# A change to a kernel

A Trainium2 kernel in Tile. Each change is traced through the code before it is run; then its result is given, and at the end why.

## The inputs

The reference program's inputs, by name, type and shape:

~~~text
x: float32 [2708, 128]
adj: float32 [2708, 2708]
L0_gnn_W: float32 [128, 128]
L0_gnn_b: float32 [128]
L1_gnn_W: float32 [128, 128]
L1_gnn_a: float32 [1, 256]
L2_gnn_weight: float32 [128, 128]
L2_gnn_bias: float32 [128]
L3_gnn_node_weight: float32 [256, 128]
L3_gnn_node_bias: float32 [128]
L3_gnn_edge_weight: float32 [128, 128]
L3_gnn_edge_bias: float32 [128]
~~~

## The kernel

This version passes the check below. Parts that the changes do not touch are left out, as marked.

~~~python
from contextlib import ExitStack
import concourse.bass as bass
import concourse.tile as tile
from concourse import mybir
from concourse.masks import make_identity
from concourse._compat import with_exitstack
F32 = mybir.dt.float32
BF16 = mybir.dt.bfloat16
I32 = mybir.dt.int32
AF = mybir.ActivationFunctionType
ALU = mybir.AluOpType
AX = mybir.AxisListType
N = 2708
F = 128
P = 128
NT = (N + P - 1) // P
NP = NT * P
BW = 512
NB = (N + BW - 1) // BW
RES = 4
HALF = N // 2
SB = 18
NF = (N + SB - 1) // SB
NFE = NF + 1
CAP = 126
DSTEP = CAP // SB
GM = 26
BIG = 3.0e38
RC_MAX = 10.0
MAXNORM = 1.0 - 0.004
MIN_NORM = 1e-15
MIN_NORM2 = 1e-30
LN_EPS = 1e-5
def rows(t):
    return min(P, N - t * P)
def width(b):
    return min(BW, N - b * BW)
def tiles(b):
    return range(b * (BW // P), min(NT, (b + 1) * (BW // P)))
@with_exitstack
def kernel_body(
    ctx: ExitStack,
    tc: tile.TileContext,
    xT: bass.AP,
# ... lines 45 to 57 left out
):
    nc = tc.nc
    const = ctx.enter_context(tc.tile_pool(name="const", bufs=1))
    res_pool = ctx.enter_context(tc.tile_pool(name="res", bufs=1))
    big = ctx.enter_context(tc.tile_pool(name="big", bufs=1))
    blk = ctx.enter_context(tc.tile_pool(name="blk", bufs=2))
    col = ctx.enter_context(tc.tile_pool(name="col", bufs=1))
    psum = ctx.enter_context(tc.tile_pool(name="psum", bufs=1, space=bass.MemoryType.PSUM))
    ident = const.tile([P, P], F32, tag="ident", name="ident")
    make_identity(nc, ident)
    ones = const.tile([P, P], F32, tag="ones", name="ones")
# ... lines 69 to 92 left out
    unit0 = iota("unit0", 2, 0, -1, 1)
    nc.gpsimd.tensor_scalar(unit0, unit0, 0.0, None, op0=ALU.is_equal)
# ... lines 95 to 115 left out
    w2T_s = load_const(w2T, [P, F], "w2T_s")
    b2_s = load_const(b2.partition_broadcast(P), [P, F], "b2_s")
    w3_s = const.tile([P, 3 * F], F32, tag="w3_s", name="w3_s")
# ... lines 119 to 121 left out
    b3n_s = load_const(b3n.partition_broadcast(P), [P, F], "b3n_s")
    b3e_s = load_const(b3e.partition_broadcast(P), [P, F], "b3e_s")
    def acc_tile(b, name):
        return psum.tile([P, BW], F32, tag=f"acc{b}", name=name)
    def ps_tile(name):
        return psum.tile([P, BW], F32, tag="ps", name=name, bufs=2)
    def big_tile(tag, name, node_major=True, bufs=1):
        shape = [P, NT, F] if node_major else [P, NP]
        return big.tile(shape, F32, tag=tag, name=name, bufs=bufs)
    def bslice(b):
        return slice(b * BW, b * BW + width(b))
    resident = {}
    def stream_pool():
        return tc.tile_pool(name="stream", bufs=3)
    def a_row(pool, k):
        if k in resident:
            return resident[k]
        if k < RES:
            t = res_pool.tile([P, N], F32, tag=f"res{k}", name=f"res{k}")
            resident[k] = t
        else:
            t = pool.tile([P, N], F32, tag="as", name=f"as{k}")
        nc.sync.dma_start(out=t[: rows(k), :], in_=adjT[k * P : k * P + rows(k), :])
        return t
    def column_sums(dst, sq, b, w_col):
        for t in tiles(b):
            o = t * P - b * BW
            nc.tensor.matmul(dst[:, t : t + 1], lhsT=sq[:, o : o + P], rhs=w_col, start=True, stop=True)
    def square_block(src, b, name):
        sq = blk.tile([P, BW], F32, tag="sq", name=name)
        w = width(b)
        if w % P:
            nc.gpsimd.memset(sq[:, w : len(tiles(b)) * P], 0.0)
        nc.scalar.activation(sq[:, :w], src, AF.Square)
        return sq
    def bcast_block(src, b, name):
        ps = ps_tile(name)
        for t in tiles(b):
            o = t * P - b * BW
            nc.tensor.transpose(ps[:, o : o + P], src[:, t : t + 1].to_broadcast([P, P]), ident)
        return ps
    def node_major_products(rhs, n, evict):
        per = BW // n
        for t0 in range(0, NT, per):
            m = min(per, NT - t0)
            ps = ps_tile(f"nm{t0}")
            for u in range(m):
                nc.tensor.matmul(
                    ps[:, u * n : (u + 1) * n],
                    lhsT=x[:, (t0 + u) * P : (t0 + u + 1) * P],
                    rhs=rhs,
                    start=True,
                    stop=True,
                )
            evict(t0, m, ps[:, : m * n].rearrange("p (u n) -> p u n", n=n))
    def layernorm(s, emit=None):
        st = acc_tile(0, "ln_st")
        for b in range(NB):
            w, cs = width(b), bslice(b)
            pm = ps_tile(f"mean{b}")
            nc.tensor.matmul(pm[:, :w], lhsT=mean_w, rhs=s[:, cs], start=True, stop=True)
            nc.vector.tensor_sub(s[:, cs], s[:, cs], pm[:, :w])
            sq = square_block(s[:, cs], b, f"lnsq{b}")
            column_sums(st, sq, b, mean_w[:, 0:1])
        rstd = col.tile([P, NT], F32, tag="rstd", name="rstd")
        root = nc.scalar.activation(rstd, st[:, :NT], AF.Sqrt, bias=eps_c)
        nc.vector.reciprocal(rstd, rstd)
        for b in range(NB):
            w, cs = width(b), bslice(b)
            pr = bcast_block(rstd, b, f"lnr{b}")
            nc.vector.tensor_mul(x[:, cs], s[:, cs], pr[:, :w])
            if emit is not None:
                emit(cs)
        return root
    def c_tile(name, n=NT):
        return col.tile([P, n], F32, tag=name, name=name)
    def clipped_norm(name, src, n=NT):
        t = c_tile(name, n)
        nc.vector.tensor_scalar(t, src, MIN_NORM2, None, op0=ALU.max)
        nc.scalar.activation(t, t, AF.Sqrt)
        return t
    def proj_scale(name, norm, n=NT):
        t = c_tile(name, n)
        nc.vector.tensor_scalar(t, norm, MAXNORM, None, op0=ALU.max)
        nc.vector.reciprocal(t, t)
        nc.vector.tensor_scalar(t, t, MAXNORM, None, op0=ALU.mult)
        return t
    def artanh(name, z0):
# ... lines 210 to 215 left out
        nc.scalar.activation(lg, lg, AF.Ln)
        w = c_tile(name + "w")
        nc.vector.tensor_mul(w, z, z)
        ser = c_tile(name + "s")
        nc.vector.tensor_scalar(ser, w, 1.0 / 19.0, None, op0=ALU.mult)
        for d in (17, 15, 13, 11, 9, 7, 5, 3):
            nc.vector.scalar_tensor_tensor(ser, ser, 1.0 / d, w, op0=ALU.add, op1=ALU.mult)
        nc.vector.scalar_tensor_tensor(ser, ser, 1.0, z, op0=ALU.add, op1=ALU.mult)
        nc.vector.scalar_tensor_tensor(ser, z, 0.3, ser, op0=ALU.is_lt, op1=ALU.mult)
        nc.vector.tensor_scalar(w, z, 0.3, 0.5, op0=ALU.is_ge, op1=ALU.mult)
        nc.vector.tensor_mul(lg, lg, w)
        nc.vector.tensor_add(ser, ser, lg)
        return ser
    def divided(name, a, b, n=NT):
        t = c_tile(name, n)
        nc.vector.reciprocal(t, b)
        nc.vector.tensor_mul(t, a, t)
        return t
    def multiplied(name, a, b, n=NT):
        t = c_tile(name, n)
        nc.vector.tensor_mul(t, a, b)
# ... lines 237 to 243 stand in the diff
            slices, uacc = {}, {}
            def leaky_exp(t):
                nc.vector.scalar_tensor_tensor(t, t, 0.01, t, op0=ALU.mult, op1=ALU.max)
                nc.scalar.activation(t, t, AF.Exp)
            def prepare(i):
                b, j = steps[i]
                w, jw = width(b), rows(j)
                if j == 0:
                    pr = ps_tile(f"rb{b}")
                    nc.tensor.matmul(
                        pr[:, :w], lhsT=w_row.to_broadcast([P, P]), rhs=x[:, bslice(b)], start=True, stop=True
                    )
                    rb[b] = lp.tile([P, BW], F32, tag="rb", name=f"rb{b}")
                    nc.scalar.copy(rb[b][:, :w], pr[:, :w])
                pc = ps_tile(f"pc{i}")
                nc.tensor.matmul(
                    pc[:, :jw], lhsT=w_col.to_broadcast([P, P]), rhs=x[:, j * P : j * P + jw], start=True, stop=True
                )
                d = lp.tile([P, NT, P], F32, tag="den", name=f"den{i}")
                for k in range(NT):
                    nc.scalar.activation(d[:, k, :jw], pc[:, :jw], AF.Identity, bias=rc[:, k, 1:2])
                leaky_exp(d[:, :, :jw])
                den[i] = d
                dt = lp.tile([P, BW], F32, tag="den_t", name=f"den_t{i}")
# ... lines 268 to 270 left out
            def numerator(i):
# ... lines 272 to 274 left out
                num = acc_tile(i % 4, f"num{i}")
# ... lines 276 to 281 left out
                            slices[k] = slp.tile([P, BW], F32, tag="sl", name=f"sl{b}_{k}")
# ... lines 283 to 288 left out
                att = lp.tile([P, BW], F32, tag="att", name=f"att{i}")
                inv = lp.tile([P, BW], F32, tag="inv", name=f"inv{i}")
# ... lines 291 to 298 left out
            def aggregate(i, att):
                b, j = steps[i]
                w, jw = width(b), rows(j)
                if j == 0:
                    uacc[b] = acc_tile(4 + b % 2, f"uacc{b}")
                nc.tensor.matmul(
                    uacc[b][:, :w], lhsT=xw[:jw, j, :], rhs=att[:jw, :w], start=(j == 0), stop=(j == NT - 1)
                )
                if j == NT - 1:
                    ut = lp.tile([P, BW], F32, tag="ut", name=f"ut{b}", bufs=1)
                    nc.vector.tensor_copy(ut[:, :w], uacc.pop(b)[:, :w])
                    pu = ps_tile(f"pu{b}")
                    for t in tiles(b):
                        o, kw = t * P - b * BW, rows(t)
                        nc.tensor.transpose(pu[:kw, o : o + P], ut[:, o : o + kw], ident)
                        nc.vector.tensor_copy(u_sb[:kw, t, :], pu[:kw, o : o + P])
            prepare(0)
            pending = None
            for i in range(len(steps)):
                if i + 1 < len(steps):
                    prepare(i + 1)
                att = numerator(i)
                if pending is not None:
# ... lines 322 to 327 stand in the diff
            at = a_row(sp, k)
            kw = rows(k)
            for b in range(NB):
                nc.tensor.matmul(
                    deg[b][0:1, : width(b)],
                    lhsT=ones[:kw, 0:1],
                    rhs=at[:kw, bslice(b)],
                    start=(k == 0),
                    stop=(k == NT - 1),
                )
            below = blk.tile([P, N], BF16, tag="below", name=f"below{k}", bufs=1)
            nc.scalar.activation(
                below[:kw, :], at[:kw, :], AF.Relu, scale=-1.0, accum_out=neg_sum[:kw, k : k + 1]
            )
        deg_row = big_tile("z1", "deg_row", node_major=False)
        nc.gpsimd.memset(deg_row[0:1, N:], 1.0)
        dps = ps_tile("dps")
        for b in range(NB):
            nc.vector.tensor_copy(deg_row[0:1, bslice(b)], deg[b][0:1, : width(b)])
            for t in tiles(b):
# ... lines 348 to 364 left out
        z = big_tile("z0", "z_l0")
# ... lines 366 to 370 left out
        acc = [acc_tile(b, f"a0_{b}") for b in range(NB)]
        for k in range(NT):
            at = a_row(sp, k)
            kw = rows(k)
            for b in range(NB):
                nc.tensor.matmul(
# ... lines 377 to 381 left out
                    skip_group_check=True,
                )
        for b in range(NB):
            for t in tiles(b):
                o, kw = t * P - b * BW, rows(t)
                nc.tensor.matmul(
# ... lines 388 to 392 left out
                    skip_group_check=True,
                )
        d_all = big_tile("z1", "d_all", node_major=False)
        s = big_tile("z2", "s0", node_major=False)
        for b in range(NB):
            w, cs = width(b), bslice(b)
# ... lines 399 to 408 left out
    w_col = w1ext[:, F : F + 1]
    w_row = w1ext[:, F + 1 : F + 2]
    xw = big_tile("z0", "xw")
    rc = col.tile([P, NT, 2], F32, tag="rc", name="rc")
    def evict_xw(t0, m, ps):
        nc.vector.tensor_copy(xw[:, t0 : t0 + m, :], ps[:, :, :F])
        nc.scalar.copy(rc[:, t0 : t0 + m, :], ps[:, :, F : F + 2])
    node_major_products(w1ext, F + 2, evict_xw)
    xw_d = tc.dram_tile([NP, F], F32, name="xw_d")
    nc.sync.dma_start(out=xw_d.rearrange("(t p) f -> p t f", p=P), in_=xw)
    r_c = c_tile("r_c")
    c_c = c_tile("c_c")
    for t, i in ((c_c, 0), (r_c, 1)):
        nc.vector.tensor_scalar(t, rc[:, :, i], RC_MAX, -RC_MAX, op0=ALU.min, op1=ALU.max)
    e1 = c_tile("e1")
    e2 = c_tile("e2")
    gj = c_tile("gj")
    nc.scalar.activation(e1, r_c, AF.Exp)
    nc.scalar.activation(e2, r_c, AF.Exp, scale=0.01)
    nc.scalar.activation(gj, c_c, AF.Exp, scale=0.99)
    negc = c_tile("negc")
    nc.vector.tensor_scalar(negc, c_c, -1.0, None, op0=ALU.mult)
    nc.vector.tensor_add(negc, negc, pad_big)
    r_b = big_tile("z2", "r_b", node_major=False)
    q_b = big_tile("z1", "q_b", node_major=False)
    for b in range(NB):
        w, cs = width(b), bslice(b)
        pr = bcast_block(r_c, b, f"rb{b}")
        nc.vector.tensor_copy(r_b[:, cs], pr[:, :w])
# ... lines 438 to 445 stand in the diff
        inval = gp.tile([P, GM], F32, tag="inval", name="inval")
        row_i = gp.tile([P, 2, GM], I32, tag="row_i", name="row_i")
        xw_i = gp.tile([P, GM], I32, tag="xw_i", name="xw_i")
        with tc.tile_pool(name="sort", bufs=1) as st_p:
            def srt(shape, name, dt=F32, bufs=1, tag=None):
                return st_p.tile(shape, dt, tag=tag or name, name=name, bufs=bufs)
            rank_ps = ps_tile("rank_ps")
            for t in range(NT):
                kw = rows(t)
                o = t * P
                cm = srt([P, NP], f"cm{t}", BF16, 2, "cm")
                dg = srt([P, P], f"dgc{t}", BF16, 2, "dgc")
                rk = r_c[:kw, t : t + 1]
                nc.gpsimd.memset(cm[:kw, N:], 0.0)
                if t:
                    nc.vector.tensor_scalar(cm[:kw, :o], r_b[:kw, :o], rk, None, op0=ALU.is_gt)
                if o + P < N:
                    nc.vector.tensor_scalar(
                        cm[:kw, o + P : N], r_b[:kw, o + P : N], rk, None, op0=ALU.is_ge
                    )
                nc.vector.scalar_tensor_tensor(
                    dg[:kw, :kw], r_b[:kw, o : o + kw], rk, upper[:kw, :kw], op0=ALU.is_ge, op1=ALU.mult
                )
                nc.vector.scalar_tensor_tensor(
                    cm[:kw, o : o + kw], r_b[:kw, o : o + kw], rk, dg[:kw, :kw], op0=ALU.is_gt, op1=ALU.max
                )
                for s in range(NT):
                    nc.tensor.matmul(
# ... lines 474 to 478 left out
                        skip_group_check=True,
# ... lines 480 to 574 left out
            pos = srt(grid, "pos")
# ... lines 576 to 604 left out
            jps = ps_tile("jps")
            for dst, sl, val in ((kps, qk, vk), (jps, mj, vj)):
                for t in range(NT):
                    oh = srt([P, P], f"ohs{t}", F32, 3, "ohs")
                    nc.vector.tensor_scalar(oh, iota_0, sl[:, t : t + 1], None, op0=ALU.is_equal)
                    nc.tensor.matmul(
                        dst[:, : 3 * GM],
# ... lines 612 to 614 left out
                        stop=(t == NT - 1),
                    )
            nc.vector.tensor_copy(ks, kps[:, : 3 * GM].rearrange("p (g n) -> p g n", n=3))
            nc.vector.tensor_copy(js, jps[:, : 3 * GM].rearrange("p (g n) -> p g n", n=3))
            for h in range(2):
                fi = srt([P, GM], f"fi{h}", F32, 2, "fi")
                nc.vector.tensor_scalar(fi, ks[:, :, 0], float(h), 0.0, op0=ALU.add, op1=ALU.max)
                nc.vector.tensor_scalar(row_i[:, h, :], fi, float(2 * N - 1), None, op0=ALU.min)
            fj_i = srt([P, GM], "fj_i")
            nc.vector.tensor_scalar(fj_i, js[:, :, 0], float(N), 0.0, op0=ALU.add, op1=ALU.max)
# ... lines 625 to 648 stand in the diff
                at = a_row(sp, k)
                kw = rows(k)
                for b in range(NB):
                    o = 32 * (b % 4)
                    nc.tensor.matmul(
                        tot[b][o : o + 1, : width(b)],
                        lhsT=e1[:kw, k : k + 1],
                        rhs=at[:kw, bslice(b)],
                        start=(k == 0),
                        stop=(k == NT - 1),
                    )
# ... lines 660 to 908 stand in the diff
    import concourse.tile as _tile
    from concourse import mybir as _mybir
    from concourse.bass_utils import run_bass_kernel_spmd as _run
    a = {name: _np.asarray(v) for name, v in inputs.items()}
    laid = {
        "xT": a["x"].T,
        "adjT": a["adj"].T,
        "w0T": a["L0_gnn_W"].T,
        "b0": a["L0_gnn_b"].reshape(F, 1),
        "w1": a["L1_gnn_W"],
        "w1T": a["L1_gnn_W"].T,
        "a1": a["L1_gnn_a"].reshape(2, F).T,
# ... lines 921 to 929 left out
    for name, v in laid.items():
        v = _np.ascontiguousarray(v)
        arrays[f"in_{name}_dram"] = v
        args.append(nc.dram_tensor(f"in_{name}_dram", v.shape, _mybir.dt.from_np(v.dtype), kind="ExternalInput").ap())
    args.append(nc.dram_tensor("out_0_dram", (F, N), _mybir.dt.float32, kind="ExternalOutput").ap())
# ... lines 935 to 938 left out
~~~

## The check

Each version is built for the chip and then run in the instruction-level simulator with its race detector on. The run must end, and the outputs must be finite and agree with the reference within bounds. A version can fail by a data race, a semaphore race, a deadlock, NaN or inf, wrong values, a read of memory that it has not written, or a refusal by the build. The simulator fills memory that was never written with NaN and refuses most reads of bytes that still belong to an earlier tile. Tile gives a tile its slot at its first write; tiles of one tag take their slots in the order in which the code first writes them, while other ready work may be reordered; a deadlock over slots is found when the kernel is built. The race detector takes semaphore waits and drains, with what follows from them, as order. Queue order serves between TensorE's matmuls and transposes, except in the row-tile case below; on another engine it does not order a compute instruction's write after an earlier compute instruction's read, whatever the distance. It also counts as data races, when nothing orders them, two engines on one PSUM bank and 32-partition quadrant, reads included; two matmuls from different row tiles of one tiling mode into one bank and quadrant; and two Pool instructions in which different Q7 cores both read or both write the same 16 partitions, the cores being counted from each operand's start partition. A wait on an engine's compute instruction covers its earlier compute instructions. Most reads of SBUF or PSUM bytes last written under another tensor's name are refused, padding included.

## Change 1, to the kernel above

~~~diff
--- before.py
+++ after.py
@@ -237,7 +237,7 @@
         return t
     def dense_attention(u_sb, xw_d, rc, w_row, w_col):
         with tc.tile_pool(name="l1", bufs=2) as lp, tc.tile_pool(name="slices", bufs=NT - RES) as slp:
-            xw = lp.tile([P, NT, F], F32, tag="xw", name="xw_again", bufs=1)
+            xw = big_tile("z1", "xw_again")
             nc.sync.dma_start(out=xw, in_=xw_d.rearrange("(t p) f -> p t f", p=P))
             steps = [(b, j) for b in range(NB) for j in range(NT)]
             den, den_t, rb = {}, {}, {}
@@ -322,6 +322,189 @@
                     aggregate(*pending)
                 pending = (i, att)
             aggregate(*pending)
+    def rest_of_net(u_sb, signed):
+        with stream_pool() as sp, tc.tile_pool(name="l3", bufs=1) as l3:
+            acc = [acc_tile(b, f"a1_{b}") for b in range(NB)]
+            for k in range(NT):
+                at = a_row(sp, k)
+                kw = rows(k)
+                for b in range(NB):
+                    nc.tensor.matmul(
+                        acc[b][:, : width(b)],
+                        lhsT=u_sb[:kw, k, :],
+                        rhs=at[:kw, bslice(b)],
+                        start=(k == 0),
+                        stop=(k == NT - 1),
+                    )
+            s = big_tile("z1", "s1", node_major=False)
+            for b in range(NB):
+                cs = bslice(b)
+                nc.vector.tensor_add(s[:, cs], acc[b][:, : width(b)], x[:, cs])
+            layernorm(s)
+            st = acc_tile(0, "xn_st")
+            for b in range(NB):
+                sq = square_block(x[:, bslice(b)], b, f"xsq{b}")
+                column_sums(st, sq, b, ones[:, 0:1])
+            xn = clipped_norm("xn", st[:, :NT])
+            mx = big_tile("z0", "mx")
+            tmp = big_tile("z2", "l2_tmp")
+            def evict_mx(t0, m, ps):
+                nc.vector.tensor_copy(mx[:, t0 : t0 + m, :], ps)
+                nc.scalar.activation(tmp[:, t0 : t0 + m, :], ps, AF.Square)
+            node_major_products(w2T_s, F, evict_mx)
+            y = const.tile([P, F], F32, tag="y", name="y")
+            ysq = const.tile([P, F], F32, tag="ysq", name="ysq")
+            y2 = c_tile("y2", 1)
+            nc.vector.tensor_mul(ysq, b2_s, b2_s)
+            nc.vector.tensor_reduce(y2, ysq, AX.X, ALU.add)
+            bn = clipped_norm("bn", y2, 1)
+            bt = c_tile("bt", 1)
+            nc.scalar.activation(bt, bn, AF.Tanh)
+            bs = multiplied("bs", divided("bq", bt, bn, 1), proj_scale("bp", bt, 1), 1)
+            nc.vector.tensor_scalar(y, b2_s, bs, None, op0=ALU.mult)
+            nc.vector.tensor_mul(ysq, y, y)
+            nc.vector.tensor_reduce(y2, ysq, AX.X, ALU.add)
+            mx2 = c_tile("mx2")
+            nc.vector.tensor_reduce(mx2, tmp, AX.X, ALU.add)
+            mxy = c_tile("mxy")
+            nc.vector.tensor_mul(tmp, mx, y.unsqueeze(1).to_broadcast([P, NT, F]))
+            nc.vector.tensor_reduce(mxy, tmp, AX.X, ALU.add)
+            mxn = clipped_norm("mxn", mx2)
+            arg = multiplied("arg", divided("ratio", mxn, xn), artanh("at", xn))
+            th = c_tile("th")
+            nc.scalar.activation(th, arg, AF.Tanh)
+            pj = proj_scale("pj", th)
+            alpha = multiplied("alpha", divided("tq", th, mxn), pj)
+            rn = multiplied("rn", th, pj)
+            x2 = multiplied("x2", rn, rn)
+            xy1 = multiplied("xy1", mxy, alpha)
+            nc.vector.tensor_scalar(xy1, xy1, 2.0, 1.0, op0=ALU.mult, op1=ALU.add)
+            dn = c_tile("dn")
+            nc.vector.scalar_tensor_tensor(dn, x2, y2, xy1, op0=ALU.mult, op1=ALU.add)
+            nc.vector.tensor_scalar(dn, dn, MIN_NORM, None, op0=ALU.max)
+            nc.vector.reciprocal(dn, dn)
+            ca = c_tile("ca")
+            nc.vector.scalar_tensor_tensor(ca, xy1, y2, alpha, op0=ALU.add, op1=ALU.mult)
+            nc.vector.tensor_mul(ca, ca, dn)
+            cb = c_tile("cb")
+            nc.vector.tensor_scalar(cb, x2, -1.0, 1.0, op0=ALU.mult, op1=ALU.add)
+            nc.vector.tensor_mul(cb, cb, dn)
+            h = big_tile("z1", "h")
+            for t in range(NT):
+                nc.scalar.activation(h[:, t, :], mx[:, t, :], AF.Copy, scale=ca[:, t : t + 1])
+                nc.vector.scalar_tensor_tensor(
+                    h[:, t, :], y, cb[:, t : t + 1], h[:, t, :], op0=ALU.mult, op1=ALU.add
+                )
+            h2 = c_tile("h2")
+            nc.scalar.activation(tmp, h, AF.Square)
+            nc.vector.tensor_reduce(h2, tmp, AX.X, ALU.add)
+            hn = clipped_norm("hn", h2)
+            hp = proj_scale("hp", hn)
+            pn = multiplied("pn", hn, hp)
+            nc.vector.tensor_scalar(pn, pn, MIN_NORM, None, op0=ALU.max)
+            fac = multiplied("fac", divided("lq", artanh("at", pn), pn), hp)
+            nc.vector.tensor_mul(h, h, fac.unsqueeze(2).to_broadcast([P, NT, F]))
+            acc = [acc_tile(b, f"a2_{b}") for b in range(NB)]
+            for k in range(NT):
+                at = a_row(sp, k)
+                kw = rows(k)
+                for b in range(NB):
+                    nc.tensor.matmul(
+                        acc[b][:, : width(b)],
+                        lhsT=h[:kw, k, :],
+                        rhs=at[:kw, bslice(b)],
+                        start=(k == 0),
+                        stop=(k == NT - 1),
+                    )
+            s = big_tile("z2", "s2", node_major=False)
+            su = ps_tile("su")
+            for b in range(NB):
+                w, cs = width(b), bslice(b)
+                sq = square_block(acc[b][:, :w], b, f"usq{b}")
+                column_sums(su, sq, b, ones[:, 0:1])
+                nc.vector.tensor_scalar(s[:, cs], acc[b][:, :w], 0.0, None, op0=ALU.max)
+                sq = square_block(s[:, cs], b, f"rsq{b}")
+                column_sums(su[:, NT : 2 * NT], sq, b, ones[:, 0:1])
+            un = clipped_norm("un", su[:, :NT])
+            vr = clipped_norm("vr", su[:, NT : 2 * NT])
+            ut_ = c_tile("utanh")
+            nc.scalar.activation(ut_, un, AF.Tanh)
+            up = proj_scale("up", ut_)
+            upn = multiplied("upn", ut_, up)
+            nc.vector.tensor_scalar(upn, upn, MIN_NORM, None, op0=ALU.max)
+            c1 = multiplied("c1", divided("uq", ut_, un), up)
+            nc.vector.tensor_mul(c1, c1, divided("ul", artanh("at", upn), upn))
+            vn = multiplied("vn", c1, vr)
+            nc.vector.tensor_scalar(vn, vn, MIN_NORM, None, op0=ALU.max)
+            vt = c_tile("vt")
+            nc.scalar.activation(vt, vn, AF.Tanh)
+            g = multiplied("g", divided("vq", vt, vn), proj_scale("vp", vt))
+            nc.vector.tensor_mul(g, g, c1)
+            for b in range(NB):
+                w, cs = width(b), bslice(b)
+                pg = bcast_block(g, b, f"pg{b}")
+                nc.vector.tensor_mul(s[:, cs], s[:, cs], pg[:, :w])
+                nc.vector.tensor_add(s[:, cs], s[:, cs], x[:, cs])
+            layernorm(s)
+            n_mask = 2 if signed else 1
+            edge = big_tile("z2", "edge")
+            nd = [l3.tile([P, NT, 3, F], BF16, tag=f"nd{n}", name=f"nd{n}") for n in range(n_mask)]
+            def evict_p(t0, m, ps):
+                nc.vector.tensor_copy(edge[:, t0 : t0 + m, :], ps[:, :, 2 * F :])
+                for n in range(n_mask):
+                    rest = blk.tile([P, F], F32, tag="rest", name=f"rest{t0}_{n}", bufs=3)
+                    for u in range(m):
+                        part = ps[:, u, n * F : (n + 1) * F]
+                        dst = nd[n][:, t0 + u]
+                        nc.scalar.copy(dst[:, 0, :], part)
+                        nc.vector.tensor_sub(rest, part, dst[:, 0, :])
+                        nc.scalar.copy(dst[:, 1, :], rest)
+                        nc.vector.tensor_sub(dst[:, 2, :], rest, dst[:, 1, :])
+            node_major_products(w3_s, 3 * F, evict_p)
+            bsum = const.tile([P, F], F32, tag="bsum", name="bsum")
+            nc.vector.tensor_add(bsum, b3n_s, b3e_s)
+            acc = [acc_tile(b, f"a3_{b}") for b in range(NB)]
+            for k in range(NT):
+                at = a_row(sp, k)
+                kw = rows(k)
+                masks = []
+                for n in range(n_mask):
+                    m = l3.tile([P, N], BF16, tag=f"mask{n}", name=f"mask{n}_{k}", bufs=3 - n_mask)
+                    op = ALU.is_lt if n else ALU.is_gt
+                    nc.vector.tensor_scalar(m[:kw, :], at[:kw, :], 0.0, None, op0=op)
+                    masks.append(m)
+                dg = blk.tile([P, P], F32, tag="dg", name=f"dg{k}")
+                nc.vector.tensor_mul(dg[:kw, :kw], at[:kw, k * P : k * P + kw], ident[:kw, :kw])
+                steps = [(edge[:kw, k, :], at)]
+                for n in range(n_mask):
+                    steps += [(nd[n][:kw, k, i, :], masks[n]) for i in range(3)]
+                for i, (w3k, m) in enumerate(steps):
+                    for b in range(NB):
+                        nc.tensor.matmul(
+                            acc[b][:, : width(b)],
+                            lhsT=w3k,
+                            rhs=m[:kw, bslice(b)],
+                            start=(k == 0 and i == 0),
+                            stop=(k == NT - 1 and i == len(steps) - 1 and b < NB - 1),
+                            skip_group_check=True,
+                        )
+                b = k * P // BW
+                o = k * P - b * BW
+                nc.tensor.matmul(
+                    acc[b][:, o : o + kw],
+                    lhsT=bsum[:kw, :],
+                    rhs=dg[:kw, :kw],
+                    start=False,
+                    stop=(k == NT - 1),
+                    skip_group_check=True,
+                )
+            s = big_tile("z0", "s3", node_major=False)
+            for b in range(NB):
+                cs = bslice(b)
+                nc.vector.scalar_tensor_tensor(
+                    s[:, cs], x[:, cs], 2.0, acc[b][:, : width(b)], op0=ALU.mult, op1=ALU.add
+                )
+            layernorm(s, emit=lambda cs: nc.sync.dma_start(out=outT[:, cs], in_=x[:, cs]))
     with stream_pool() as sp:
         deg = [acc_tile(b, f"deg{b}") for b in range(NB)]
         for k in range(NT):
@@ -438,8 +621,6 @@
         nc.scalar.activation(q_b[:, cs], pr[:, :w], AF.Exp, scale=0.99)
     flag_i = col.tile([1, 1], I32, tag="flag_i", name="flag_i")
     with tc.tile_pool(name="grp", bufs=1) as gp:
-        w_all = gp.tile([P, GM, P], F32, tag="w_all", name="w_all")
-        xw_g = gp.tile([P, GM, F], F32, tag="xw_g", name="xw_g")
         suf0 = gp.tile([1, N], F32, tag="suf0", name="suf0")
         ks = gp.tile([P, GM, 3], F32, tag="ks", name="ks")
         js = gp.tile([P, GM, 3], F32, tag="js", name="js")
@@ -625,24 +806,6 @@
             nc.vector.tensor_scalar(xw_i, fj_i, float(N), None, op0=ALU.min)
             nc.vector.tensor_scalar(inval, js[:, :, 2], -1.0, 1.0, op0=ALU.mult, op1=ALU.add)
             nc.vector.tensor_scalar(inval, inval, 1.0e-18, None, op0=ALU.max)
-            sc = srt([P, GM], "sc")
-            nc.vector.tensor_scalar(sc, ks[:, :, 1], -1.0, unit0[:, 0:1], op0=ALU.mult, op1=ALU.add)
-            bi = srt([P, GM], "bi")
-            nc.vector.tensor_scalar(bi, ks[:, :, 2], unit0[:, 1:2], None, op0=ALU.add)
-            nc.vector.tensor_copy(w_all[:, :, 0], sc)
-            nc.vector.tensor_copy(w_all[:, :, 1], bi)
-            for g in range(GM):
-                pg = ps_tile(f"gb{g}")
-                nc.tensor.transpose(pg[:, :P], js[:, g, 1:2].to_broadcast([P, P]), ident)
-                nc.scalar.activation(
-                    w_all[:, g, 2:], pg[:, 2:P], AF.Relu, scale=sc[:, g : g + 1], bias=bi[:, g : g + 1]
-                )
-                nc.gpsimd.indirect_dma_start(
-                    out=xw_g[:, g, :],
-                    out_offset=None,
-                    in_=xw_d,
-                    in_offset=bass.IndirectOffsetOnAxis(ap=xw_i[:, g : g + 1], axis=0),
-                )
         with tc.tile_pool(name="stream1", bufs=3) as sp:
             tot = [acc_tile(b, f"t1_{b}") for b in range(NB)]
             for k in range(NT):
@@ -660,249 +823,107 @@
             for b in range(NB):
                 o = 32 * (b % 4)
                 nc.vector.tensor_copy(suf0[0:1, bslice(b)], tot[b][o : o + 1, : width(b)])
-        adj_h = adjT.rearrange("k (h w) -> (k h) w", h=2)
-        chunks = [(0, BW), (BW, 2 * BW), (2 * BW, HALF)]
-        with tc.tile_pool(name="main", bufs=1) as mp:
-            ut = big_tile("z0", "ut", node_major=False)
-            nc.gpsimd.memset(ut[:, N:], 0.0)
-            for h in range(2):
-                h0 = h * HALF
-                uacc = [acc_tile(c, f"uacc{h}_{c}") for c in range(3)]
-                gat = {}
-                num_tags = [("acc3", 1), ("acc4", 1), ("acc5", 1), ("ps", 2), ("ps", 2)]
-                def gather(g):
-                    gat[g] = mp.tile([P, HALF], F32, tag="gat", name=f"gat{h}_{g}", bufs=4)
+        def grouped_attention(u_sb):
+            adj_h = adjT.rearrange("k (h w) -> (k h) w", h=2)
+            chunks = [(0, BW), (BW, 2 * BW), (2 * BW, HALF)]
+            with tc.tile_pool(name="main", bufs=1) as mp:
+                w_all = mp.tile([P, GM, P], F32, tag="w_all", name="w_all")
+                xw_g = mp.tile([P, GM, F], F32, tag="xw_g", name="xw_g")
+                sc = mp.tile([P, GM], F32, tag="sc", name="sc")
+                nc.vector.tensor_scalar(sc, ks[:, :, 1], -1.0, unit0[:, 0:1], op0=ALU.mult, op1=ALU.add)
+                bi = mp.tile([P, GM], F32, tag="bi", name="bi")
+                nc.vector.tensor_scalar(bi, ks[:, :, 2], unit0[:, 1:2], None, op0=ALU.add)
+                nc.vector.tensor_copy(w_all[:, :, 0], sc)
+                nc.vector.tensor_copy(w_all[:, :, 1], bi)
+                for g in range(GM):
+                    pg = ps_tile(f"gb{g}")
+                    nc.tensor.transpose(pg[:, :P], js[:, g, 1:2].to_broadcast([P, P]), ident)
+                    nc.scalar.activation(
+                        w_all[:, g, 2:], pg[:, 2:P], AF.Relu, scale=sc[:, g : g + 1], bias=bi[:, g : g + 1]
+                    )
                     nc.gpsimd.indirect_dma_start(
-                        out=gat[g],
+                        out=xw_g[:, g, :],
                         out_offset=None,
-                        in_=adj_h,
-                        in_offset=bass.IndirectOffsetOnAxis(ap=row_i[:, h, g : g + 1], axis=0),
+                        in_=xw_d,
+                        in_offset=bass.IndirectOffsetOnAxis(ap=xw_i[:, g : g + 1], axis=0),
                     )
-                def aggregate(g, att):
+                ut = big_tile("z0", "ut", node_major=False)
+                nc.gpsimd.memset(ut[:, N:], 0.0)
+                for h in range(2):
+                    h0 = h * HALF
+                    uacc = [acc_tile(c, f"uacc{h}_{c}") for c in range(3)]
+                    gat = {}
+                    num_tags = [("acc3", 1), ("acc4", 1), ("acc5", 1), ("ps", 2), ("ps", 2)]
+                    def gather(g):
+                        gat[g] = mp.tile([P, HALF], F32, tag="gat", name=f"gat{h}_{g}", bufs=4)
+                        nc.gpsimd.indirect_dma_start(
+                            out=gat[g],
+                            out_offset=None,
+                            in_=adj_h,
+                            in_offset=bass.IndirectOffsetOnAxis(ap=row_i[:, h, g : g + 1], axis=0),
+                        )
+                    def aggregate(g, att):
+                        for c, (ca, cb) in enumerate(chunks):
+                            nc.tensor.matmul(
+                                uacc[c][:, : cb - ca],
+                                lhsT=xw_g[:, g, :],
+                                rhs=att[:, ca:cb],
+                                start=(g == 0),
+                                stop=(g == GM - 1),
+                            )
+                    for g in range(3):
+                        gather(g)
+                    nc.vector.memset(gat[0][0:2, :], 0.0)
+                    nc.vector.tensor_copy(gat[0][0:1, :], suf0[0:1, h0 : h0 + HALF])
+                    pending = None
+                    for g in range(GM):
+                        if g + 3 < GM:
+                            gather(g + 3)
+                        ln_n = mp.tile([P, HALF], F32, tag="ln_n", name=f"ln{h}_{g}", bufs=2)
+                        att = mp.tile([P, HALF], F32, tag="att", name=f"att{h}_{g}", bufs=3)
+                        nc.vector.tensor_scalar(
+                            att, q_b[:, h0 : h0 + HALF], js[:, g, 1:2], 1.0, op0=ALU.mult, op1=ALU.max
+                        )
+                        for c, (ca, cb) in enumerate(chunks):
+                            tag, nb = num_tags[(3 * g + c) % 5]
+                            num = psum.tile([P, BW], F32, tag=tag, name=f"num{h}_{g}_{c}", bufs=nb)
+                            nc.tensor.matmul(
+                                num[:, : cb - ca], lhsT=w_all[:, g, :], rhs=gat[g][:, ca:cb], start=True, stop=True
+                            )
+                            if g + 1 < GM:
+                                nc.vector.tensor_copy(gat[g + 1][0:2, ca:cb], num[0:2, : cb - ca])
+                            nc.scalar.activation(
+                                ln_n[:, ca:cb],
+                                num[:, : cb - ca],
+                                AF.Ln,
+                                scale=js[:, g, 2:3],
+                                bias=inval[:, g : g + 1],
+                            )
+                        nc.scalar.activation(ln_n, ln_n, AF.Exp, scale=-1.0)
+                        nc.vector.tensor_mul(att, att, ln_n)
+                        if pending is not None:
+                            aggregate(*pending)
+                        pending = (g, att)
+                    aggregate(*pending)
                     for c, (ca, cb) in enumerate(chunks):
-                        nc.tensor.matmul(
-                            uacc[c][:, : cb - ca],
-                            lhsT=xw_g[:, g, :],
-                            rhs=att[:, ca:cb],
-                            start=(g == 0),
-                            stop=(g == GM - 1),
+                        nc.vector.tensor_copy(ut[:, h0 + ca : h0 + cb], uacc[c][:, : cb - ca])
+                for b in range(NB):
+                    pu = ps_tile(f"pu{b}")
+                    for t in tiles(b):
+                        o, kw = t * P - b * BW, rows(t)
+                        nc.tensor.transpose(pu[:, o : o + P], ut[:, t * P : (t + 1) * P], ident)
+                        nc.vector.tensor_scalar(
+                            u_sb[:kw, t, :], pu[:kw, o : o + P], e2[:kw, t : t + 1], None, op0=ALU.mult
                         )
-                for g in range(3):
-                    gather(g)
-                nc.vector.memset(gat[0][0:2, :], 0.0)
-                nc.vector.tensor_copy(gat[0][0:1, :], suf0[0:1, h0 : h0 + HALF])
-                pending = None
-                for g in range(GM):
-                    if g + 3 < GM:
-                        gather(g + 3)
-                    ln_n = mp.tile([P, HALF], F32, tag="ln_n", name=f"ln{h}_{g}", bufs=2)
-                    att = mp.tile([P, HALF], F32, tag="att", name=f"att{h}_{g}", bufs=3)
-                    nc.vector.tensor_scalar(
-                        att, q_b[:, h0 : h0 + HALF], js[:, g, 1:2], 1.0, op0=ALU.mult, op1=ALU.max
-                    )
-                    for c, (ca, cb) in enumerate(chunks):
-                        tag, nb = num_tags[(3 * g + c) % 5]
-                        num = psum.tile([P, BW], F32, tag=tag, name=f"num{h}_{g}_{c}", bufs=nb)
-                        nc.tensor.matmul(
-                            num[:, : cb - ca], lhsT=w_all[:, g, :], rhs=gat[g][:, ca:cb], start=True, stop=True
-                        )
-                        if g + 1 < GM:
-                            nc.vector.tensor_copy(gat[g + 1][0:2, ca:cb], num[0:2, : cb - ca])
-                        nc.scalar.activation(
-                            ln_n[:, ca:cb],
-                            num[:, : cb - ca],
-                            AF.Ln,
-                            scale=js[:, g, 2:3],
-                            bias=inval[:, g : g + 1],
-                        )
-                    nc.scalar.activation(ln_n, ln_n, AF.Exp, scale=-1.0)
-                    nc.vector.tensor_mul(att, att, ln_n)
-                    if pending is not None:
-                        aggregate(*pending)
-                    pending = (g, att)
-                aggregate(*pending)
-                for c, (ca, cb) in enumerate(chunks):
-                    nc.vector.tensor_copy(ut[:, h0 + ca : h0 + cb], uacc[c][:, : cb - ca])
+        flag = nc.values_load(flag_i, min_val=0, max_val=1)
+        with tc.If(flag > 0) as cmp:
+            u_sb = big_tile("z2", "u_any")
+            dense_attention(u_sb, xw_d, rc, w_row, w_col)
+            rest_of_net(u_sb, True)
+        with cmp.Else():
             u_sb = big_tile("z2", "u_sb")
-            for b in range(NB):
-                pu = ps_tile(f"pu{b}")
-                for t in tiles(b):
-                    o, kw = t * P - b * BW, rows(t)
-                    nc.tensor.transpose(pu[:, o : o + P], ut[:, t * P : (t + 1) * P], ident)
-                    nc.vector.tensor_scalar(
-                        u_sb[:kw, t, :], pu[:kw, o : o + P], e2[:kw, t : t + 1], None, op0=ALU.mult
-                    )
-    flag = nc.values_load(flag_i, min_val=0, max_val=1)
-    with tc.If(flag > 0):
-        dense_attention(u_sb, xw_d, rc, w_row, w_col)
-    with stream_pool() as sp:
-        acc = [acc_tile(b, f"a1_{b}") for b in range(NB)]
-        for k in range(NT):
-            at = a_row(sp, k)
-            kw = rows(k)
-            for b in range(NB):
-                nc.tensor.matmul(
-                    acc[b][:, : width(b)],
-                    lhsT=u_sb[:kw, k, :],
-                    rhs=at[:kw, bslice(b)],
-                    start=(k == 0),
-                    stop=(k == NT - 1),
-                )
-        s = big_tile("z1", "s1", node_major=False)
-        for b in range(NB):
-            cs = bslice(b)
-            nc.vector.tensor_add(s[:, cs], acc[b][:, : width(b)], x[:, cs])
-        layernorm(s)
-        st = acc_tile(0, "xn_st")
-        for b in range(NB):
-            sq = square_block(x[:, bslice(b)], b, f"xsq{b}")
-            column_sums(st, sq, b, ones[:, 0:1])
-        xn = clipped_norm("xn", st[:, :NT])
-        mx = big_tile("z0", "mx")
-        tmp = big_tile("z2", "l2_tmp")
-        def evict_mx(t0, m, ps):
-            nc.vector.tensor_copy(mx[:, t0 : t0 + m, :], ps)
-            nc.scalar.activation(tmp[:, t0 : t0 + m, :], ps, AF.Square)
-        node_major_products(w2T_s, F, evict_mx)
-        y = const.tile([P, F], F32, tag="y", name="y")
-        ysq = const.tile([P, F], F32, tag="ysq", name="ysq")
-        y2 = c_tile("y2", 1)
-        nc.vector.tensor_mul(ysq, b2_s, b2_s)
-        nc.vector.tensor_reduce(y2, ysq, AX.X, ALU.add)
-        bn = clipped_norm("bn", y2, 1)
-        bt = c_tile("bt", 1)
-        nc.scalar.activation(bt, bn, AF.Tanh)
-        bs = multiplied("bs", divided("bq", bt, bn, 1), proj_scale("bp", bt, 1), 1)
-        nc.vector.tensor_scalar(y, b2_s, bs, None, op0=ALU.mult)
-        nc.vector.tensor_mul(ysq, y, y)
-        nc.vector.tensor_reduce(y2, ysq, AX.X, ALU.add)
-        mx2 = c_tile("mx2")
-        nc.vector.tensor_reduce(mx2, tmp, AX.X, ALU.add)
-        mxy = c_tile("mxy")
-        nc.vector.tensor_mul(tmp, mx, y.unsqueeze(1).to_broadcast([P, NT, F]))
-        nc.vector.tensor_reduce(mxy, tmp, AX.X, ALU.add)
-        mxn = clipped_norm("mxn", mx2)
-        arg = multiplied("arg", divided("ratio", mxn, xn), artanh("at", xn))
-        th = c_tile("th")
-        nc.scalar.activation(th, arg, AF.Tanh)
-        pj = proj_scale("pj", th)
-        alpha = multiplied("alpha", divided("tq", th, mxn), pj)
-        rn = multiplied("rn", th, pj)
-        x2 = multiplied("x2", rn, rn)
-        xy1 = multiplied("xy1", mxy, alpha)
-        nc.vector.tensor_scalar(xy1, xy1, 2.0, 1.0, op0=ALU.mult, op1=ALU.add)
-        dn = c_tile("dn")
-        nc.vector.scalar_tensor_tensor(dn, x2, y2, xy1, op0=ALU.mult, op1=ALU.add)
-        nc.vector.tensor_scalar(dn, dn, MIN_NORM, None, op0=ALU.max)
-        nc.vector.reciprocal(dn, dn)
-        ca = c_tile("ca")
-        nc.vector.scalar_tensor_tensor(ca, xy1, y2, alpha, op0=ALU.add, op1=ALU.mult)
-        nc.vector.tensor_mul(ca, ca, dn)
-        cb = c_tile("cb")
-        nc.vector.tensor_scalar(cb, x2, -1.0, 1.0, op0=ALU.mult, op1=ALU.add)
-        nc.vector.tensor_mul(cb, cb, dn)
-        h = big_tile("z1", "h")
-        for t in range(NT):
-            nc.scalar.activation(h[:, t, :], mx[:, t, :], AF.Copy, scale=ca[:, t : t + 1])
-            nc.vector.scalar_tensor_tensor(
-                h[:, t, :], y, cb[:, t : t + 1], h[:, t, :], op0=ALU.mult, op1=ALU.add
-            )
-        h2 = c_tile("h2")
-        nc.scalar.activation(tmp, h, AF.Square)
-        nc.vector.tensor_reduce(h2, tmp, AX.X, ALU.add)
-        hn = clipped_norm("hn", h2)
-        hp = proj_scale("hp", hn)
-        pn = multiplied("pn", hn, hp)
-        nc.vector.tensor_scalar(pn, pn, MIN_NORM, None, op0=ALU.max)
-        fac = multiplied("fac", divided("lq", artanh("at", pn), pn), hp)
-        nc.vector.tensor_mul(h, h, fac.unsqueeze(2).to_broadcast([P, NT, F]))
-        acc = [acc_tile(b, f"a2_{b}") for b in range(NB)]
-        for k in range(NT):
-            at = a_row(sp, k)
-            kw = rows(k)
-            for b in range(NB):
-                nc.tensor.matmul(
-                    acc[b][:, : width(b)],
-                    lhsT=h[:kw, k, :],
-                    rhs=at[:kw, bslice(b)],
-                    start=(k == 0),
-                    stop=(k == NT - 1),
-                )
-        s = big_tile("z2", "s2", node_major=False)
-        su = ps_tile("su")
-        for b in range(NB):
-            w, cs = width(b), bslice(b)
-            sq = square_block(acc[b][:, :w], b, f"usq{b}")
-            column_sums(su, sq, b, ones[:, 0:1])
-            nc.vector.tensor_scalar(s[:, cs], acc[b][:, :w], 0.0, None, op0=ALU.max)
-            sq = square_block(s[:, cs], b, f"rsq{b}")
-            column_sums(su[:, NT : 2 * NT], sq, b, ones[:, 0:1])
-        un = clipped_norm("un", su[:, :NT])
-        vr = clipped_norm("vr", su[:, NT : 2 * NT])
-        ut_ = c_tile("utanh")
-        nc.scalar.activation(ut_, un, AF.Tanh)
-        up = proj_scale("up", ut_)
-        upn = multiplied("upn", ut_, up)
-        nc.vector.tensor_scalar(upn, upn, MIN_NORM, None, op0=ALU.max)
-        c1 = multiplied("c1", divided("uq", ut_, un), up)
-        nc.vector.tensor_mul(c1, c1, divided("ul", artanh("at", upn), upn))
-        vn = multiplied("vn", c1, vr)
-        nc.vector.tensor_scalar(vn, vn, MIN_NORM, None, op0=ALU.max)
-        vt = c_tile("vt")
-        nc.scalar.activation(vt, vn, AF.Tanh)
-        g = multiplied("g", divided("vq", vt, vn), proj_scale("vp", vt))
-        nc.vector.tensor_mul(g, g, c1)
-        for b in range(NB):
-            w, cs = width(b), bslice(b)
-            pg = bcast_block(g, b, f"pg{b}")
-            nc.vector.tensor_mul(s[:, cs], s[:, cs], pg[:, :w])
-            nc.vector.tensor_add(s[:, cs], s[:, cs], x[:, cs])
-        layernorm(s)
-        prods = [big_tile(tag, f"prod{n}") for n, tag in enumerate(("z0", "z1", "z2"))]
-        def evict_p(t0, m, ps):
-            for n, eng in enumerate((nc.vector.tensor_copy, nc.scalar.copy, nc.vector.tensor_copy)):
-                eng(prods[n][:, t0 : t0 + m, :], ps[:, :, n * F : (n + 1) * F])
-        node_major_products(w3_s, 3 * F, evict_p)
-        bsum = const.tile([P, F], F32, tag="bsum", name="bsum")
-        nc.vector.tensor_add(bsum, b3n_s, b3e_s)
-        with tc.tile_pool(name="l3", bufs=2) as mp:
-            acc = [acc_tile(b, f"a3_{b}") for b in range(NB)]
-            for k in range(NT):
-                at = a_row(sp, k)
-                kw = rows(k)
-                pos = mp.tile([P, N], F32, tag="pos", name=f"pos{k}")
-                neg = mp.tile([P, N], F32, tag="neg", name=f"neg{k}")
-                dg = mp.tile([P, P], F32, tag="dg", name=f"dg{k}")
-                nc.vector.tensor_scalar(pos[:kw, :], at[:kw, :], 0.0, None, op0=ALU.is_gt)
-                nc.vector.tensor_scalar(neg[:kw, :], at[:kw, :], 0.0, None, op0=ALU.is_lt)
-                nc.vector.tensor_mul(dg[:kw, :kw], at[:kw, k * P : k * P + kw], ident[:kw, :kw])
-                for n, m in ((2, at), (0, pos), (1, neg)):
-                    for b in range(NB):
-                        nc.tensor.matmul(
-                            acc[b][:, : width(b)],
-                            lhsT=prods[n][:kw, k, :],
-                            rhs=m[:kw, bslice(b)],
-                            start=(k == 0 and n == 2),
-                            stop=(k == NT - 1 and n == 1 and b < NB - 1),
-                            skip_group_check=True,
-                        )
-                b = k * P // BW
-                o = k * P - b * BW
-                nc.tensor.matmul(
-                    acc[b][:, o : o + kw],
-                    lhsT=bsum[:kw, :],
-                    rhs=dg[:kw, :kw],
-                    start=False,
-                    stop=(k == NT - 1),
-                    skip_group_check=True,
-                )
-            s = mp.tile([P, N], F32, tag="pos", name="s3")
-            for b in range(NB):
-                cs = bslice(b)
-                nc.vector.scalar_tensor_tensor(
-                    s[:, cs], x[:, cs], 2.0, acc[b][:, : width(b)], op0=ALU.mult, op1=ALU.add
-                )
-            layernorm(s, emit=lambda cs: nc.sync.dma_start(out=outT[:, cs], in_=x[:, cs]))
+            grouped_attention(u_sb)
+            rest_of_net(u_sb, False)
 def kernel(**inputs):
     import numpy as _np
     import concourse.bacc as _bacc
~~~

### Trace

1. Hunks in order.
- Hunk 1: `xw_again` in `dense_attention` moves from pool `l1` to tag `z1` of `big` (one slot, [128, 22, 128] fp32).
- Hunk 2: new `rest_of_net(u_sb, signed)`. It opens `stream` (3 slots) and `l3` together. Layer 3 uses `edge` (`z2`), bf16 `nd{n}` [128, 22, 3, 128], bf16 `mask{n}`, `rest` and `dg` in `blk`, and `s3` in `z0`.
- Hunk 3: `w_all` and `xw_g` leave `grp`.
- Hunk 4: their filling leaves `sort`.
- Hunk 5: `grouped_attention` is new and holds `w_all`, `xw_g`, `sc`, `bi` in `main`. The `If`/`Else` now sits inside `grp`, and each arm runs one attention and `rest_of_net`.

2. SBUF per partition, pools open across both arms. One adjacency row is 2708 × 4 = 10832 bytes, padded to 32 gives 10848. A `big` tile is 22 × 128 × 4 = 11264.
- `res`: 4 × 10848 = 43392.
- `big`: `z0`, `z1`, `z2` = 33792. The allocation of `x` is left out; it is read as [128, 2816] fp32, 11264.
- `blk`: `sq` 2 × 2048 = 4096, `below` 5440, new `rest` 3 × 512 = 1536, new `dg` 2 × 512 = 1024; 12096 in all.
- `const`, printed tiles of 512 bytes or more: `ident`, `ones`, `w2T_s`, `b2_s`, `b3n_s`, `b3e_s`, `y`, `ysq`, `bsum` at 512 each, and `w3_s` 1536; 6144.
- `grp`: `suf0` 10848, `ks` and `js` 320 each, `row_i` 224, `inval` and `xw_i` 128 each; 11968.
- `col`: some 60 tags of about 96 bytes, near 6000.
The base is about 124600, plus constants in left-out lines.

3. Does each arm fit? The Trainium skill, "SBUF — State Buffer", gives about 208 KiB usable, 212992 bytes.
- Signed `rest_of_net`: `stream` 32544, `nd` 2 × 16896 = 33792, masks 2 × 1 × 5440 = 10880; 77216, total near 201800.
- Unsigned: 32544 + 16896 + 2 × 5440 = 60320.
- `dense_attention`: `slices` 18 × 2048 = 36864, `den` 22528, `rb`, `den_t`, `att`, `inv` 16384, `ut` 2048; 77824, total near 202400. In this phase the old version held `xw` (11264) in `l1` with `grp` closed; the new one holds `grp` (11968) instead, a growth of about 700 bytes plus 2560 in `blk`.
- `main`: `gat`, `ln_n`, `att` 9 × 5440 = 48960, `w_all` and `xw_g` 26624 (moved from `grp`), 256 for `sc`, `bi`.
The margin is near 10 KiB before the unseen constants, so the printed lines show no overflow.

4. Tag `z1` through the arms. `q_b` is written before `grp` under `z1`. The `If` arm writes `xw_again` to `z1` with `dma_start(out=xw, ...)`, then `s1`, then `h`. The `Else` arm reads `q_b[:, h0 : h0 + HALF]` in every group. Each arm writes `u_sb` on `z2`, whose earlier holder `r_b` is read only in `sort` in the printed lines. `z0` holds `xw`, whose last printed read is the store to `xw_d`. Only `z1` has a holder that is still alive when an arm asks for it.

5. Can `xw_again` get its slot? `big_tile` passes `bufs=1`, so `z1` has one slot. A tile is released once all its accessors are done. The accessors of `q_b` include the `tensor_scalar(att, q_b[...], ...)` instructions, and those stand in the `Else` arm, traced after the whole `If` arm. The `If`/`Else` is scheduled as one unit, with nothing from outside interleaved.
- First write of `xw_again`: needs the `z1` slot.
- The slot: held by `q_b` until its release.
- The release: depends on 52 reads (2 halves × 26 groups) inside `Else`.
- `Else`: forms one unit with the `If` arm, which cannot finish without `xw` for `aggregate`, `lhsT=xw[:jw, j, :]`.
At run time only one arm executes, so the overwrite would harm no value, but the slot order as written closes a cycle. In the old version every `q_b` read preceded the `If` and the branch took no `big` slot. No printed line releases `q_b` for one arm alone. `s1` and `h` in the `If` arm wait on the same slot. The Trainium skill does not say how slots are treated across arms. By the stated slot rule this is a deadlock found at the build.

6. PSUM in `evict_p`. `per = 512 // 384 = 1`, so `m = 1` and `t0` runs 0 to 21. VectorE reads `ps[:, :, 2 * F :]`, ScalarE copies `part`, VectorE subtracts from `part`; all lie in one bank. Tile serializes pairs of two engines on one bank within a tensor, which closes this. `tensor_sub(rest, part, dst[:, 0, :])` has one PSUM input, within the limit of one that the Trainium skill states under "PSUM — Partial Sum Buffer". Banks: `acc0` to `acc5` and two `ps`, 8.

7. Layer 3 loop. Signed: one slot per mask tag; `mask0_1` waits for the matmuls that read `mask0_0`, and these need only `nd`, `edge` and `acc`. No cycle arises. At `k = 0`, `i = 0` starts all six banks; at `k = 10` the diagonal goes to `b = 2`, `o = 256`; at `k = 21`, `kw = 20`, `b = 5`, `o = 128`, columns 128 to 148, equal to `width(5) = 148`. The `nd` matmuls pair bf16 with bf16 and accumulate in fp32 PSUM. Three bf16 parts carry about 24 bits and the masks are exactly 0 or 1, so precision is kept. Whether the builder asks for permission for bf16 matmuls is not visible; the `rank_ps` operands are left out.

8. `z` order in `rest_of_net`: `s1` (z1), `mx` (z0), `l2_tmp` (z2, after the last `u_sb` read in `a1`), `h` (z1), `s2` (z2), `edge` (z2, after `layernorm` has read `s2`), `s3` (z0, after `mx` is spent on `h`). Each predecessor finishes without its successor.

9. Moved reads. `ks`, `js`, `row_i`, `xw_i`, `inval`, `suf0` stay alive because `grp` encloses both arms. `u_any` is no longer prefilled; `tensor_copy(u_sb[:kw, t, :], ...)` writes the rows that `u_sb[:kw, k, :]` reads, 20 rows at `t = 21`. `resident` was filled before the branch. The unsigned arm drops the negative mask, which is right only if `flag_i` covers negative entries; those lines are left out, and `neg_sum` is all that is printed.

10. Weighing. Space is close but fits on the printed figures, and the PSUM, mask and precision checks close. The one open fault is step 5: `z1` has one slot, `q_b` is still to be read in `Else`, and the `If` arm first writes `xw_again` to that tag. It depends on no schedule or input and comes before any simulation. A refusal for space or a builder check ranks behind it. The forecast is a slot deadlock at the build.

Verdict before the run: it deadlocks (chance of passing: 27 in 100).

### Result

The version deadlocked.

~~~text
DeadlockException: Deadlock detected!
Tile xw_again_2182 (needed by I-2183, InstDMACopy from kernel.py::241) is waiting for a slot of tag 'z1' of pool 'big' (bufs=1); all of that tag's slots are held by q_b_856.
Tile dg2_12057 (needed by I-12058, InstTensorTensor from kernel.py::477) is waiting for a slot of tag 'dg' of pool 'blk' (bufs=2); all of that tag's slots are held by dg0_11959, dg1_12008.
Tile sl1_4_3659 (needed by I-3660, InstDMACopy from kernel.py::283) is waiting for a slot of tag 'sl' of pool 'slices' (bufs=18); all of that tag's slots are held by sl0_10_2273, sl0_11_2276, sl0_12_2279, sl0_13_2282, sl0_14_2285, sl0_15_2288, sl0_16_2291, sl0_17_2294, sl0_18_2297, sl0_19_2300, sl0_20_2303, sl0_21_2306, sl0_4_2255, sl0_5_2258, sl0_6_2261, sl0_7_2264, sl0_8_2267, sl0_9_2270.
Tile den_t4_2468 (needed by I-2469, InstActivation from kernel.py::268) is waiting for a slot of tag 'den_t' of pool 'l1' (bufs=2); all of that tag's slots are held by den_t2_2343, den_t3_2406.
Tile att2_2433 (needed by I-2437, InstTensorScalarPtr from kernel.py::293) is waiting for a slot of tag 'att' of pool 'l1' (bufs=2); all of that tag's slots are held by att0_2309, att1_2370.
Tile inv4_2558 (needed by I-2559, InstTensorScalarPtr from kernel.py::291) is waiting for a slot of tag 'inv' of pool 'l1' (bufs=2); all of that tag's slots are held by inv2_2434, inv3_2496.
Tile num6_2658 (needed by I-2659, InstMatmult from kernel.py::287) is waiting for a slot of tag 'acc2' of pool 'psum' (bufs=1); all of that tag's slots are held by num2_2410.
Tile den8_2691 (needed by I-2692, InstActivation from kernel.py::264) is waiting for a slot of tag 'den' of pool 'l1' (bufs=2); all of that tag's slots are held by den6_2567, den7_2629.
Tile pc10_2813 (needed by I-2814, InstMatmult from kernel.py::259) is waiting for a slot of tag 'ps' of pool 'psum' (bufs=2); all of that tag's slots are held by pc8_2689, pc9_2751.
[cut]
~~~

## Trying a fix

Step 5 found this fault: xw_again_2182 waits for the one z1 slot, held by q_b_856, whose group reads stand in Else. Moving only xw_again would leave s1 and h waiting. Rebuilding q_b from r_c inside grouped_attention frees the slot for all three.

~~~diff
--- before.py
+++ after.py
@@ -825,4 +825,9 @@
                 nc.vector.tensor_copy(suf0[0:1, bslice(b)], tot[b][o : o + 1, : width(b)])
         def grouped_attention(u_sb):
+            q_b = big_tile("z1", "q_again", node_major=False)
+            for b in range(NB):
+                w, cs = width(b), bslice(b)
+                pr = bcast_block(r_c, b, f"qb{b}")
+                nc.scalar.activation(q_b[:, cs], pr[:, :w], AF.Exp, scale=0.99)
             adj_h = adjT.rearrange("k (h w) -> (k h) w", h=2)
             chunks = [(0, BW), (BW, 2 * BW), (2 * BW, HALF)]
~~~

The local q_b takes all reads in Else, so the outer tile is released before the branch unless a left-out line reads it later. Column tile r_c has its own tag, not rewritten in the printed arms. The z1 order becomes q_b, xw_again, s1, h, then q_again, s1, h; no space is added. Six short-lived ps tiles are added. The remaining risk is a second fault in the new arms that the deadlock hid. Chance of passing: 70 in 100.

The patched version passed the check.

The pass confirms that all printed tiles of `z1` get their slot in both arms; the patched version was not run on a chip. The patch cures the fault for the check and keeps the change whole. It gives up a single filling: `Else` repeats six blocks of broadcasts and `Exp`. The outer `q_b` has no reader left in the printed lines; its tile and filling line could go if no left-out line uses them, which no run tested.

## Why change 1 failed

By the slot rule in the check, a tile takes its slot at its first write; Tile frees the slot only after the last access to its holder. The message shows `q_b` still holding the slot when the `If` arm asks for it: its reads in `Else` count, although only one of the arms executes. In the original kernel every read of `q_b` came before the `If`, and `xw_again` lay in pool `l1`, so no holder of `z1` was still to be read when the branch began.

On a chip. The build stops while the instructions are being ordered, so no program exists and nothing reaches a chip.

The trace in hindsight. The forecast was right, by the real cause. Step 5 decided it, and the message settles its doubt about slots across arms. The patched version keeps the layer 3 code, so the builder accepts the bf16 matmuls questioned in step 7. Steps 2 and 3 rested on left-out lines for `x` and the constants and on an estimate for `col`; the patched version opens the same pools and adds no tag, and its pass bears out that the space suffices. Step 9 rested on left-out lines for `flag_i`, and the pass does not show which arm executed. The trace named no second fault, and the run after the patch showed none.

To carry over. When code moves into the arms of an `If`/`Else`, list for each tag of which an arm writes a new tile which tiles hold its slots at the branch, and check whether a tile whose slot the arm needs is still read or written in either arm or after them.
